# A change to a kernel

A Trainium2 kernel in Tile for eight cores. Each change is traced through the code before it is run; then its result is given, and at the end why.

## The inputs

From the reference program:

~~~python
kernel_name = 'mk_adj_preln_d2_adj_512_5e125e'
~~~

The reference program's inputs, by name, type and shape, before any split over the cores:

~~~text
x: bfloat16 [128, 128, 512]
adj: bfloat16 [128, 128, 128]
L0_gnn_W1: bfloat16 [1024, 512]
L0_gnn_b1: bfloat16 [1024]
L0_gnn_gamma: bfloat16 [1024]
L0_gnn_beta: bfloat16 [1024]
L0_gnn_W2: bfloat16 [512, 1024]
L0_gnn_b2: bfloat16 [512]
L1_gnn_W: bfloat16 [512, 1024]
~~~

## The kernel

This version passes the check below.

~~~python
from contextlib import ExitStack
import concourse.bass as bass
from concourse import mybir
from concourse.libnrt import get_dma_mask_from_physical, logical_to_physical_core_id
from concourse.masks import make_identity
BF = mybir.dt.bfloat16
F32 = mybir.dt.float32
ALU = mybir.AluOpType
ACTF = mybir.ActivationFunctionType
AX = mybir.AxisListType
ENG = mybir.EngineType
P = 128
NB = 16
NP = NB // 2
D = 512
DH = 1024
KD = D // P
KH = DH // P
NARMS = 256
ND = 12
NF = 13
OPEN = 7
NT = OPEN - 1
def input_shard_spec():
    return {
        "x": (("core_a", "core_b", "hbm"), None, None),
        "adj": (("core_a", "core_b", "hbm"), None, None),
    }
def kernel(tc, ins, outs):
    with ExitStack() as es:
        _kernel(tc, ins, outs, es)
def _kernel(tc, ins, outs, es):
    nc = tc.nc
    x, adj = ins["x"], ins["adj"]
    W1, b1 = ins["L0_gnn_W1"], ins["L0_gnn_b1"]
    gamma, beta = ins["L0_gnn_gamma"], ins["L0_gnn_beta"]
    W2, b2, W = ins["L0_gnn_W2"], ins["L0_gnn_b2"], ins["L1_gnn_W"]
    out = outs[0]
    def pool(name, bufs, space=None):
        kw = {} if space is None else {"space": space}
        return es.enter_context(tc.tile_pool(name=name, bufs=bufs, **kw))
    PS = bass.MemoryType.PSUM
    const = pool("const", 1)
    landp = pool("land", 1)
    dramp = pool("landd", 1, bass.MemoryType.DRAM)
    sp_ = pool("setup", 1)
    gp = pool("gp", 3)
    bp = pool("bp", 4)
    sm = pool("small", 4)
    pab = pool("pab", 2, PS)
    pc = pool("pc", 1, PS)
    pst = pool("pst", 1, PS)
    pye = pool("pye", 2, PS)
    pd = pool("pd", 2, PS)
    land = [dramp.tile([7, P, D], BF, name=f"land{n}") for n in range(ND)]
    land += [None if n == ND else landp.tile([P, 7, D], BF, name=f"land{n}") for n in range(ND, NB)]
    chunks = [(0, 2), (2, 2), (4, 2), (6, 2), (8, 4), (12, 4)]
    xchunks = [(0, 2), (2, 2), (4, 2), (6, 2), (8, 8)]
    SMALL = 4
    chunk_of = {b: ci for ci, (s, n) in enumerate(chunks) for b in range(s, s + n)}
    xchunk_of = {b: ci for ci, (s, n) in enumerate(xchunks) for b in range(s, s + n)}
    adjs = [sp_.tile([P, n, P], BF, name=f"adj{ci}") for ci, (s, n) in enumerate(chunks)]
    wbs = [sp_.tile([P, n, P], BF, name=f"wb{ci}") for ci, (s, n) in enumerate(chunks)]
    xs = [sp_.tile([P, n, D], BF, name=f"x{ci}") for ci, (s, n) in enumerate(xchunks)]
    def x_of(i):
        ci = xchunk_of[i]
        return xs[ci][:, i - xchunks[ci][0], :]
    def load_adj(ci, eng):
        s, n = chunks[ci]
        eng.dma_start(out=adjs[ci][:], in_=adj[s:s + n, :, :].rearrange("n c e -> c n e"))
    def load_wb(ci, eng):
        s, n = chunks[ci]
        eng.dma_start(out=wbs[ci][:], in_=adj[s:s + n, 0, :].partition_broadcast(P))
    def load_x(ci, eng):
        s, n = xchunks[ci]
        eng.dma_start(out=xs[ci][:], in_=x[s:s + n, :, :].rearrange("n c d -> c n d"))
    w1t = const.tile([P, KD, DH], BF, name="w1t")
    w2t = landp.tile([P, KH, D], BF, tag="w2t", name="w2t")
    wt = const.tile([P, KH, D], BF, name="wt")
    vec = const.tile([24, P], BF, name="vec")
    b2b = const.tile([P, D], BF, name="b2b")
    ident = const.tile([P, P], BF, name="ident")
    eps = const.tile([P, 1], F32, name="eps")
    ones = const.tile([P, P], BF, name="ones")
    warm = const.tile([P, 1], F32, name="warm")
    idle = const.tile([P, D], BF, name="idle")
    def fill(n):
        ps = pc.tile([P, D], F32, tag="c", name="warmps")
        for _ in range(n):
            nc.tensor.matmul(ps[:], lhsT=idle[:, 0:P], rhs=idle[:], start=True, stop=True)
    def begin():
        load_adj(0, nc.sync)
        load_wb(0, nc.scalar)
        load_x(0, nc.sync)
        nc.sync.dma_start(out=vec[0:8, :], in_=b1[:].rearrange("(k p) -> k p", p=P))
        nc.scalar.dma_start(out=vec[8:16, :], in_=gamma[:].rearrange("(k p) -> k p", p=P))
        make_identity(nc, ident[:])
        nc.gpsimd.dma_start(out=vec[16:24, :], in_=beta[:].rearrange("(k p) -> k p", p=P))
        nc.sync.dma_start_transpose(out=w1t[:, :, 0:DH // 2], in_=W1[0:DH // 2, :])
        load_adj(1, nc.sync)
        load_wb(1, nc.sync)
        load_x(1, nc.sync)
        nc.sync.dma_start_transpose(out=w1t[:, :, DH // 2:DH], in_=W1[DH // 2:DH, :])
        load_x(2, nc.sync)
        nc.sync.dma_start_transpose(out=w2t[:], in_=W2[:, :])
        load_adj(2, nc.sync)
        load_wb(2, nc.sync)
        load_x(3, nc.sync)
        load_adj(3, nc.sync)
        load_wb(3, nc.sync)
        nc.sync.dma_start(out=b2b[:], in_=b2[:].partition_broadcast(P))
        nc.sync.dma_start_transpose(out=wt[:], in_=W[:, :])
        load_adj(4, nc.sync)
        load_wb(4, nc.sync)
        load_x(4, nc.sync)
        load_adj(5, nc.sync)
        load_wb(5, nc.sync)
        nc.vector.memset(idle[:], 0.0)
        nc.vector.memset(ones[:], 1.0)
        nc.vector.memset(eps[:], 1e-5)
        nc.scalar.activation(warm[:], eps[:], ACTF.Sqrt)
    vcol = const.tile([P, 24], F32, name="vcol")
    gbcol = const.tile([P, KH, 2], BF, name="gbcol")
    wdiag = const.tile([P, 2, KD, P], BF, name="wdiag")
    w2c = const.tile([P, KH, D], BF, name="w2c")
    wmean = const.tile([P, D], F32, name="wmean")
    wsum = const.tile([P, 2, KD], F32, name="wsum")
    bw2 = const.tile([P, D], F32, name="bw2")
    def prep_vec():
        vps = pd.tile([P, 24], BF, tag="d", name="vps")
        nc.tensor.transpose(vps[:], vec[:], ident[0:24, 0:24])
        nc.vector.tensor_copy(vcol[:], vps[:])
        nc.vector.tensor_scalar(out=gbcol[:, :, 0], in0=vcol[:, 8:16], scalar1=1.0 / DH, scalar2=None, op0=ALU.mult)
        nc.vector.tensor_copy(gbcol[:, :, 1], vcol[:, 16:24])
    def prep_sums():
        bps = pye.tile([P, KD, 2], F32, tag="ye", name="bps")
        for o in range(KD):
            for k in range(KH):
                nc.tensor.matmul(bps[:, o, :], lhsT=w2t[:, k, o * P:(o + 1) * P], rhs=gbcol[:, k, :],
                                 start=(k == 0), stop=(k == KH - 1))
        st["bps"] = bps
    def g_diag(j):
        if j == 0:
            nc.vector.tensor_copy(wsum[:], st["bps"][:].rearrange("p o j -> p j o"))
            yield
        for o in range(KD):
            if j == 0:
                nc.vector.tensor_scalar(out=wdiag[:, j, o, :], in0=ident[:], scalar1=wsum[:, j, o:o + 1], scalar2=None, op0=ALU.mult)
            else:
                nc.vector.tensor_scalar(out=wdiag[:, j, o, :], in0=ident[:], scalar1=wsum[:, j, o:o + 1], scalar2=None, op0=ALU.mult)
            yield
    def prep_row(j):
        ps = pc.tile([P, D], F32, tag="c", name="mps") if j == 0 else pye.tile([P, D], F32, tag="ye", name="b2ps")
        nc.tensor.matmul(ps[:], lhsT=ones[:], rhs=wdiag[:, j, :, :], start=True, stop=True)
        nc.scalar.copy((bw2 if j else wmean)[:], ps[:])
    w2gs = {}
    def prep_w2g(ks):
        for k in ks:
            w2g = gp.tile([P, D], BF, tag="w2g", name="w2g", bufs=5)
            nc.vector.tensor_scalar(out=w2g[:], in0=w2t[:, k, :], scalar1=vcol[:, 8 + k:9 + k], scalar2=None, op0=ALU.mult)
            w2gs[k] = w2g
    def prep_w2c(ks):
        for k in ks:
            if k in w2gs:
                nc.gpsimd.tensor_tensor(out=w2c[:, k, :], in0=w2gs[k][:], in1=wmean[:], op=ALU.subtract)
            else:
                nc.vector.scalar_tensor_tensor(out=w2c[:, k, :], in0=w2t[:, k, :], scalar=vcol[:, 8 + k:9 + k], in1=wmean[:],
                                               op0=ALU.mult, op1=ALU.subtract)
    st = {}
    def setup_h(ci):
        s, n = chunks[ci]
        T = lambda nm: sp_.tile([P, n, P], BF, name=f"{nm}{ci}")
        H, HT, HDT = T("H"), T("HT"), T("HDT")
        nc.vector.tensor_scalar(out=H[:], in0=adjs[ci][:], scalar1=0.0, scalar2=None, op0=ALU.not_equal)
        if ci >= SMALL:
            nc.sync.dma_start_transpose(out=HT[:], in_=H[:].rearrange("p n e -> p (n e)"))
        st["h", ci] = H
        st["c", ci] = (HT, HDT)
    def setup_ht(ci):
        s, n = chunks[ci]
        ps_, tag = (pab, "ab") if ci == 1 else (pd, "d")
        hps = ps_.tile([P, n, P], BF, tag=tag, name="hps")
        for b in range(n):
            nc.tensor.transpose(hps[:, b, :], st["h", ci][:, b, :], ident[:])
        nc.scalar.copy(st["c", ci][0][:], hps[:])
    def row_sums(dst, src, n):
        for b in range(n):
            junk = sm.tile([P, P], BF, tag="junk", name="junk")
            nc.scalar.activation(junk[:], src[:, b, :], ACTF.Copy, accum_out=dst[:, b:b + 1])
    def g_dn(ci):
        s, n = chunks[ci]
        wb, H = wbs[ci], st["h", ci]
        (nc.gpsimd if ci in (1, 4, 5) else nc.vector).tensor_tensor(out=wb[:], in0=H[:], in1=wb[:], op=ALU.mult)
        yield
        dn = sp_.tile([P, n], F32, name=f"dn{ci}")
        if ci in (1, 2):
            row_sums(dn, wb, n)
        else:
            nc.vector.tensor_reduce(out=dn[:], in_=wb[:], axis=AX.X, op=ALU.add)
        yield
        dr = sp_.tile([P, n], F32, name=f"dr{ci}")
        nc.vector.tensor_scalar(out=dr[:], in0=dn[:], scalar1=1e-30, scalar2=None, op0=ALU.max)
        yield
        nc.vector.reciprocal(dr[:], dr[:])
        yield
        nc.vector.scalar_tensor_tensor(out=dn[:], in0=dn[:], scalar=0.0, in1=dr[:], op0=ALU.is_gt, op1=ALU.mult)
        yield
        for b in range(n):
            if ci >= SMALL or ci == 0:
                nc.scalar.activation(wb[:, b, :], H[:, b, :], ACTF.Copy, scale=dn[:, b:b + 1])
            else:
                nc.vector.tensor_scalar(out=wb[:, b, :], in0=H[:, b, :], scalar1=dn[:, b:b + 1], scalar2=None, op0=ALU.mult)
        if ci >= SMALL:
            nc.sync.dma_start_transpose(out=st["c", ci][1][:], in_=wb[:].rearrange("p n e -> p (n e)"))
        yield
    def setup_be(ci):
        s, n = chunks[ci]
        H = st["h", ci]
        bps = pst.tile([P, n], F32, tag="s", name="beps")
        for b in range(n):
            nc.tensor.matmul(bps[:, b:b + 1], lhsT=H[:, b, :], rhs=ones[:, 0:1], start=True, stop=True)
        st["beps", ci] = bps
    def g_be(ci):
        s, n = chunks[ci]
        be = sp_.tile([P, n], F32, name=f"be{ci}")
        nc.vector.tensor_scalar(out=be[:], in0=st["beps", ci][:], scalar1=1.0, scalar2=None, op0=ALU.max)
        yield
        nc.vector.reciprocal(be[:], be[:])
        st["be", ci] = be
        yield
    def setup_hdt(ci):
        if ci < SMALL:
            s, n = chunks[ci]
            dps = pd.tile([P, n, P], BF, tag="d", name="hdps")
            for b in range(n):
                nc.tensor.transpose(dps[:, b, :], wbs[ci][:, b, :], ident[:])
            st["hd", ci] = dps
    def setup_hd(ci):
        s, n = chunks[ci]
        HDT, be = st["c", ci][1], st["be", ci]
        src = st["hd", ci] if ci < SMALL else HDT
        if ci == 0:
            for b in range(n):
                nc.scalar.activation(HDT[:, b, :], src[:, b, :], ACTF.Copy, scale=be[:, b:b + 1])
        elif ci < SMALL:
            for b in range(n):
                nc.vector.tensor_scalar(out=HDT[:, b, :], in0=src[:, b, :], scalar1=be[:, b:b + 1], scalar2=None, op0=ALU.mult)
        else:
            nc.gpsimd.tensor_tensor(out=HDT[:], in0=HDT[:], in1=be[:].unsqueeze(2).to_broadcast([P, n, P]), op=ALU.mult)
    def g_an(ci):
        s, n = chunks[ci]
        at = adjs[ci]
        dg = sp_.tile([P, n], F32, name=f"dg{ci}")
        if ci < 2 or ci == 5:
            row_sums(dg, at, n)
        else:
            nc.vector.tensor_reduce(out=dg[:], in_=at[:], axis=AX.X, op=ALU.add)
        yield
        nc.vector.tensor_scalar(out=dg[:], in0=dg[:], scalar1=1e-6, scalar2=None, op0=ALU.max)
        yield
        nc.vector.reciprocal(dg[:], dg[:])
        yield
        anT = sp_.tile([P, n, P], BF, name=f"anT{ci}")
        st["an", ci] = anT
        if ci < SMALL:
            for b in range(n):
                nc.scalar.activation(at[:, b, :], at[:, b, :], ACTF.Copy, scale=dg[:, b:b + 1])
        else:
            nc.gpsimd.tensor_tensor(out=at[:], in0=at[:], in1=dg[:].unsqueeze(2).to_broadcast([P, n, P]), op=ALU.mult)
        if ci:
            nc.sync.dma_start_transpose(out=anT[:], in_=at[:].rearrange("p n e -> p (n e)"))
        yield
    def setup_ant(ci):
        s, n = chunks[ci]
        nps = pd.tile([P, n, P], BF, tag="d", name="nps")
        for b in range(n):
            nc.tensor.transpose(nps[:, b, :], adjs[ci][:, b, :], ident[:])
        nc.scalar.copy(st["an", ci][:], nps[:])
    def weave(*gens):
        gens = list(gens)
        while gens:
            for g in list(gens):
                if next(g, gens) is gens:
                    gens.remove(g)
    def steps(g, n):
        for _ in range(n):
            next(g, None)
    def ln_sqrt(mv, n, tag):
        sd = sm.tile([P, n], F32, tag=f"sd{tag}", name="sd")
        nc.scalar.activation(sd[:], mv[:, :, 1], ACTF.Sqrt, bias=eps[:])
        return mv, sd
    def ln_coef(mvsd, n, tag):
        mv, sd = mvsd
        rs = sm.tile([P, n], F32, tag=f"rs{tag}", name="rs")
        nc.vector.reciprocal(rs[:], sd[:])
        nm = sm.tile([P, n], F32, tag=f"nm{tag}", name="nm")
        nc.vector.scalar_tensor_tensor(out=nm[:], in0=mv[:, :, 0], scalar=-1.0, in1=rs[:], op0=ALU.mult, op1=ALU.mult)
        return rs, nm
    def g_ln(p):
        mv = sm.tile([P, 2, 2], F32, tag="mv1", name="mv1")
        bss = []
        for b in range(2):
            bs = sm.tile([P, 6], F32, tag="bs1", name="bs1")
            nc.vector.bn_stats(out=bs[:], in_=x_of(2 * p + b))
            bss.append(bs)
            yield
        for b in range(2):
            nc.vector.bn_aggr(out=mv[:, b, :], in_=bss[b][:])
            st["mv", p] = mv
            yield
    def ln_sd(p):
        st["mv", p] = ln_sqrt(st["mv", p], 2, "a")
    def ln1_h(p, both=False):
        rs, nm = ln_coef(st["mv", p], 2, "a")
        h = gp.tile([P, 2, D], BF, tag="h", name="h", bufs=5)
        for b in range(2):
            if b and both:
                nc.vector.tensor_scalar(out=h[:, b, :], in0=x_of(2 * p + b), scalar1=rs[:, b:b + 1], scalar2=nm[:, b:b + 1],
                                        op0=ALU.mult, op1=ALU.add)
                nc.vector.tensor_scalar(out=h[:, b, :], in0=h[:, b, :], scalar1=0.0, scalar2=None, op0=ALU.max)
            else:
                nc.scalar.activation(h[:, b, :], x_of(2 * p + b), ACTF.Relu, bias=nm[:, b:b + 1], scale=rs[:, b:b + 1])
        st["h", p, 0] = h
    def resid(p, bs=(0, 1)):
        h = st["h", p, 0]
        for b in bs:
            t = x_of(2 * p + b)
            nc.gpsimd.tensor_tensor(out=t, in0=t, in1=b2b[:], op=ALU.add)
            nc.gpsimd.tensor_tensor(out=t, in0=t, in1=h[:, b, :], op=ALU.add)
    def stage_g(p, evac=None):
        ci = chunk_of[2 * p]
        o = 2 * p - chunks[ci][0]
        HT, HDT = st["c", ci]
        ps_, tag = (pye, "ye") if p < 4 else (pst, "s")
        aps = ps_.tile([P, 2, P], F32, tag=tag, name="aps")
        for b in range(2):
            nc.tensor.matmul(aps[:, b, :], lhsT=HT[:, o + b, :], rhs=HDT[:, o + b, :], start=True, stop=True)
        AT = gp.tile([P, 2, P], BF, tag="AT", name="AT", bufs=5)
        (evac or nc.scalar.copy)(AT[:], aps[:])
        st["AT", p] = AT
    def stage_a(p, act=False):
        h, AT = st["h", p, 0], st["AT", p]
        aht = gp.tile([P, KD, 2 * P], BF, tag="aht", name="aht")
        for k2 in range(KD // 2):
            ps = pd.tile([P, 2, 2, P], F32, tag="d", name="psa")
            for kk in range(2):
                k = 2 * k2 + kk
                for b in range(2):
                    nc.tensor.matmul(ps[:, kk, b, :], lhsT=h[:, b, k * P:(k + 1) * P], rhs=AT[:, b, :], start=True, stop=True)
            (nc.scalar.copy if k2 or act else nc.vector.tensor_copy)(aht[:, 2 * k2:2 * k2 + 2, :], ps[:].rearrange("p k b c -> p k (b c)"))
        st["aht", p] = aht
    def stage_b(p, half, quarters=(0, 1), late=None):
        aht = st["aht", p]
        if half == 0 and quarters[0] == 0:
            st["r", p] = gp.tile([P, 2, KH, 2 * P], BF, tag="r", name="r")
        r = st["r", p]
        for m2 in [2 * half + j for j in quarters]:
            ps = pab.tile([P, 2, 2 * P], F32, tag="ab", name="psb")
            for mm in range(2):
                m = 2 * m2 + mm
                for k in range(KD):
                    nc.tensor.matmul(ps[:, mm, :], lhsT=w1t[:, k, m * P:(m + 1) * P], rhs=aht[:, k, :], start=(k == 0), stop=(k == KD - 1))
            def evac(ps=ps, m2=m2):
                for mm in range(2):
                    m = 2 * m2 + mm
                    nc.scalar.activation(r[:, 0, m, :], ps[:, mm, :], ACTF.Relu, bias=vcol[:, m:m + 1])
            if late is None:
                evac()
            else:
                late.append(evac)
    def g_tree(p, half):
        r = st["r", p]
        s0, s1, s2 = half * 4, half * 4 + 2, half * 4 + 4
        nc.vector.tensor_tensor(out=r[:, 1, s0:s2, :], in0=r[:, 0, s0:s2, :], in1=r[:, 0, s0:s2, :], op=ALU.mult)
        yield
        t2 = gp.tile([P, 2, 2, 2 * P], BF, tag="t2", name="t2", bufs=2)
        nc.vector.tensor_tensor(out=t2[:], in0=r[:, :, s0:s1, :], in1=r[:, :, s1:s2, :], op=ALU.add)
        yield
        th = gp.tile([P, 2, 2 * P], BF, tag=f"th{half}", name="th", bufs=2)
        nc.vector.tensor_tensor(out=th[:], in0=t2[:, :, 0, :], in1=t2[:, :, 1, :], op=ALU.add)
        st["th", p, half] = th
        yield
    def square(p, half, act=False):
        r = st["r", p]
        if act:
            nc.scalar.activation(r[:, 1, half * 4:half * 4 + 4, :], r[:, 0, half * 4:half * 4 + 4, :], ACTF.Square)
            return
        nc.gpsimd.tensor_tensor(out=r[:, 1, half * 4:half * 4 + 4, :], in0=r[:, 0, half * 4:half * 4 + 4, :],
                                in1=r[:, 0, half * 4:half * 4 + 4, :], op=ALU.mult)
    def stats(p):
        sps = pst.tile([P, 2, 2], F32, tag="s", name="sps")
        r = st["r", p]
        ths = [st.get(("th", p, half)) for half in range(2)]
        for j in range(2):
            for b in range(2):
                cols = slice(b * P, (b + 1) * P)
                parts = [r[:, j, k, cols] for k in range(KH)] if ths[0] is None else [th[:, j, cols] for th in ths]
                for k, lhsT in enumerate(parts):
                    nc.tensor.matmul(sps[:, j, b:b + 1], lhsT=lhsT, rhs=ones[:, 0:1], start=(k == 0), stop=(k == len(parts) - 1))
        st["sps", p] = sps
    def g_w2c(ks):
        for k in ks:
            prep_w2c([k])
            yield
    def g_rstd(p):
        sps = st["sps", p]
        m = sm.tile([P, 2, 2], F32, tag="m", name="m")
        nc.vector.tensor_scalar(out=m[:], in0=sps[:], scalar1=1.0 / DH, scalar2=None, op0=ALU.mult)
        yield
        v = sm.tile([P, 2], F32, tag="v", name="v")
        nc.vector.tensor_tensor(out=v[:], in0=m[:, 0, :], in1=m[:, 0, :], op=ALU.mult)
        yield
        nc.vector.tensor_tensor(out=v[:], in0=m[:, 1, :], in1=v[:], op=ALU.subtract)
        yield
        nc.vector.tensor_scalar(out=v[:], in0=v[:], scalar1=0.0, scalar2=None, op0=ALU.max)
        sd = sm.tile([P, 2], F32, tag="sdc", name="sdc")
        nc.scalar.activation(sd[:], v[:], ACTF.Sqrt, bias=eps[:])
        yield
        rs = sm.tile([P, 2], F32, tag="rsc", name="rsc")
        nc.vector.reciprocal(rs[:], sd[:])
        st["rs", p] = rs
        yield
    def stage_c(i, mid=None, late=None):
        p, b = divmod(i, 2)
        r = st["r", p]
        cps = pc.tile([P, D], F32, tag="c", name="cps")
        for k in range(KH):
            nc.tensor.matmul(cps[:], lhsT=r[:, 0, k, b * P:(b + 1) * P], rhs=w2c[:, k, :], start=(k == 0), stop=(k == KH - 1))
            if k == 4 and mid is not None:
                mid()
        def evac():
            rs = st["rs", p]
            xw = bp.tile([P, D], BF, tag="xw", name="xw", bufs=3)
            nc.vector.scalar_tensor_tensor(out=xw[:], in0=cps[:], scalar=rs[:, b:b + 1], in1=bw2[:], op0=ALU.mult, op1=ALU.add)
            st["xw", i] = xw
        if late is None:
            evac()
        else:
            late.append(evac)
    def stage_y(i, late=None, n=0):
        p, b = divmod(i, 2)
        AT, xw = st["AT", p], st["xw", i]
        yps = pye.tile([P, D], F32, tag="ye", name="yps")
        nc.tensor.matmul(yps[:], lhsT=AT[:, b, :], rhs=xw[:], start=True, stop=True)
        def g_rest():
            x1 = bp.tile([P, D], F32, tag="x1", name="x1")
            nc.vector.tensor_tensor(out=x1[:], in0=yps[:], in1=x_of(i), op=ALU.add)
            bs = sm.tile([P, 6], F32, tag="bs2", name="bs2")
            yield
            nc.vector.bn_stats(out=bs[:], in_=x1[:])
            mv = sm.tile([P, 1, 2], F32, tag="mv2", name="mv2")
            nc.vector.bn_aggr(out=mv[:, 0, :], in_=bs[:])
            st["x1", i], st["mv2", i] = x1, mv
        rest = g_rest()
        if late is None:
            weave(rest)
        else:
            steps(rest, n)
            late.append(lambda: weave(rest))
    def stage_sd(i):
        st["mv2", i] = ln_sqrt(st["mv2", i], 1, "b")
    def stage_h2(i):
        x1 = st["x1", i]
        rs, nm = ln_coef(st["mv2", i], 1, "b")
        h2 = bp.tile([P, D], BF, tag="h2", name="h2", bufs=3)
        if i < NB - 1:
            nc.scalar.activation(h2[:], x1[:], ACTF.Relu, bias=nm[:], scale=rs[:])
        else:
            other = bp.tile([P, D // 2], BF, tag="h2b", name="h2b", bufs=1)
            nc.scalar.activation(h2[:, 0:D // 2], x1[:, 0:D // 2], ACTF.Relu, bias=nm[:], scale=rs[:])
            nc.vector.tensor_scalar(out=other[:], in0=x1[:, D // 2:D], scalar1=rs[:], scalar2=nm[:], op0=ALU.mult, op1=ALU.add)
            nc.vector.tensor_scalar(out=other[:], in0=other[:], scalar1=0.0, scalar2=None, op0=ALU.max)
            st["h2b"] = other
        st["h2", i] = h2
        if i < NT:
            h2T = bp.tile([P, KD, P], BF, tag="h2T", name="h2T", bufs=3)
            nc.sync.dma_start_transpose(out=h2T[:], in_=h2[:])
            st["h2T", i] = h2T
    def stage_d(i):
        ci = chunk_of[i]
        o = i - chunks[ci][0]
        anT = st["an", ci]
        h2 = st["h2", i]
        if i < NT:
            dps = pd.tile([P, KD, P], F32, tag="d", name="dpsa")
            for k in range(KD):
                nc.tensor.matmul(dps[:, k, :], lhsT=h2[:, k * P:(k + 1) * P], rhs=anT[:, o, :], start=True, stop=True)
            cata = bp.tile([P, KD, P], BF, tag="cata", name="cata", bufs=3)
            nc.scalar.copy(cata[:], dps[:])
            st["cat", i] = (st["h2T", i], cata)
            return
        cat = bp.tile([P, KD, 2, P], BF, tag="cat", name="cat", bufs=3) if i < NB - 1 else None
        for k2 in range(KD // 2 if i < NB - 1 else 0):
            dps = pd.tile([P, 2, 2, P], F32, tag="d", name="dps")
            for kk in range(2):
                k = 2 * k2 + kk
                nc.tensor.matmul(dps[:, kk, 0, :], lhsT=h2[:, k * P:(k + 1) * P], rhs=ident[:], start=True, stop=True)
                nc.tensor.matmul(dps[:, kk, 1, :], lhsT=h2[:, k * P:(k + 1) * P], rhs=anT[:, o, :], start=True, stop=True)
            nc.scalar.copy(cat[:, 2 * k2:2 * k2 + 2, :, :], dps[:])
        if i == NB - 1:
            for k in range(KD):
                ps_, tag = ((pd, "d"), (pye, "ye"))[k % 2]
                dps = ps_.tile([P, 2, P], F32, tag=tag, name="dpsk")
                lhsT = h2[:, k * P:(k + 1) * P] if k < KD // 2 else st["h2b"][:, (k - KD // 2) * P:(k - KD // 2 + 1) * P]
                nc.tensor.matmul(dps[:, 0, :], lhsT=lhsT, rhs=ident[:], start=True, stop=True)
                nc.tensor.matmul(dps[:, 1, :], lhsT=lhsT, rhs=anT[:, o, :], start=True, stop=True)
                catk = bp.tile([P, 2, P], BF, tag=f"cat{k}", name="catk", bufs=1)
                (nc.vector.tensor_copy if k % 2 else nc.scalar.copy)(catk[:], dps[:])
                st["catk", k] = catk
        st["cat", i] = cat
    def own(i, ob, c0, c1, eng=nc.scalar):
        eng.dma_start(out=out[i, :, c0:c1], in_=ob[:])
    def stage_e(i, mid=None, between=None, before=None):
        cat, x1 = st["cat", i], st["x1", i]
        cols = ((0, D // 2), (D // 2, D)) if i >= NF else ((0, D),)
        late = i >= NF
        for piece, (c0, c1) in enumerate(cols):
            ops = (pab if late else pye).tile([P, c1 - c0], F32, tag="ab" if late else "ye", name="ops")
            for j in range(KH):
                k, half = divmod(j, 2)
                if i < NT:
                    lhsT = cat[half][:, k, :]
                else:
                    lhsT = cat[:, k, half, :] if cat is not None else st["catk", k][:, half, :]
                nc.tensor.matmul(ops[:], lhsT=lhsT, rhs=wt[:, half * KD + k, c0:c1], start=(j == 0), stop=(j == KH - 1))
                if piece and j == 3 and between is not None:
                    between()
            if c1 < D and before is not None:
                before()
            ob = bp.tile([P, c1 - c0], BF, tag="ob" if c1 - c0 == D else "obp", name="ob", bufs=NF if c1 - c0 == D else 2 * (NB - NF))
            nc.vector.scalar_tensor_tensor(out=ob[:], in0=ops[:], scalar=0.0, in1=x1[:, c0:c1], op0=ALU.max, op1=ALU.add)
            if c1 < D and mid is not None:
                mid()
            pending.append((i, ob, c0, c1))
            if coll:
                flush()
            if i == NB - 1:
                own(i, ob, c0, c1)
            elif i <= OPEN - 3:
                own(i, ob, c0, c1, nc.sync)
            elif i == NB - 2:
                st.setdefault("own", []).append((i, ob, c0, c1))
    out_r = out[:, :, :].rearrange("(r n) c d -> n r c d", r=8)
    def send(n, ob, c0, c1, cc):
        sem = cc.sems[n if c0 == 0 else NB + n - NF]
        for arm in tc.SwitchCoreId([ENG.Pool, ENG.SP], n=NARMS):
            lg = arm.logical
            rank = lg % 8
            phys = lambda r: logical_to_physical_core_id(lg - rank + r, arm.node_id_4, trn_type="TRN2")
            root = phys(0)
            if rank == 0:
                if n == 0:
                    cc.wait_entry_barrier(synchronizes=[])
                total = sum(bin(get_dma_mask_from_physical(phys(r), root)).count("1") for r in range(1, 8))
                if OPEN - 3 < n < NB - 2:
                    nc.sync.dma_start(out=out[n, :, c0:c1], in_=ob[:])
                if n < ND:
                    src, dst = [t.rearrange("r (a b) d -> a r (b d)", b=8) for t in (land[n][:], out_r[n, 1:8, :, :])]
                else:
                    src, dst = land[n][:, :, c0:c1], out_r[n, 1:8, :, c0:c1].rearrange("r c d -> c r d")
                cc.wait_inc(sem, total, acquire=[src])
                nc.sync.dma_start(out=dst, in_=src)
            else:
                dst = land[n][rank - 1, :, :] if n < ND else land[n][:, rank - 1, c0:c1]
                mask = get_dma_mask_from_physical(phys(rank), root)
                engines = bin(mask).count("1")
                done = cc.sems[2 * NB - NF + (engines < 16)]
                cc.remote_dma(dst, ob[:], remote_sem=sem, pid=root % 8, routing_id=arm.pa.rid,
                              dma_engine_mask=mask, local_sem=done)
                cc.wait_inc(done, engines, acquire_for_writing=[ob[:]],
                            block_collective=n == NB - 1 and c1 == D)
    coll, pending = {}, []
    def flush():
        for piece in pending:
            send(*piece, coll["cc"])
        pending.clear()
    def open_cc():
        land[ND] = landp.tile([P, KH, D], BF, tag="w2t", name=f"land{ND}")[:, 0:7, :]
        coll["cc"] = es.enter_context(tc.collective(replica_groups=[list(range(8))], shared_outs=[t[:] for t in land], sems=2 * NB - NF + 2))
    def slot(i, early=None, ahead=False):
        p, b = divmod(i, 2)
        q = p + 2
        hook = (early or {}).get
        call = lambda name: [f() for f in hook(name, [])]
        if b == 0 and q < NP and not ahead:
            stage_a(q)
        if i:
            stage_h2(i - 1)
        if b == 1 and q + 1 < NP:
            ln1_h(q + 1)
        call("start")
        (hook("xw") or (lambda: stage_c(i)))()
        call("c")
        gens = []
        if b == 1 and p + 1 < NP:
            stats(p + 1)
            gens.append(g_rstd(p + 1))
            steps(gens[0], 4)
        if b == 1 and q < NP and i > 1:
            gens.insert(0, g_tree(q, 0))
        elif b == 0 and 2 < q - 1 < NP:
            gens.append(g_tree(q - 1, 1))
        if b == 0 and q + 1 < NP:
            gens.append(g_ln(q + 1))
        weave(*gens)
        if i >= 2:
            stage_e(i - 2)
        elif q < NP:
            stage_b(q, b, (0,))
        call("e")
        if b == 1 and q + 1 < NP:
            stage_g(q + 1)
        stage_y(i)
        call("y")
        if i >= 1:
            stage_d(i - 1)
        if q < NP and i >= 2 and not ahead:
            stage_b(q, b, (0,))
        call("b")
        stage_sd(i)
        if b == 0 and q + 1 < NP:
            ln_sd(q + 1)
        call("sd")
        if q < NP and not ahead:
            stage_b(q, b, (1,))
        if b == 1 and p > 0 and q + 1 < NP:
            resid(q + 1)
        call("end")
    with tc.manual_schedule(engines={ENG.PE, ENG.DVE, ENG.Activation}):
        with tc.manual_schedule(engines={ENG.Pool, ENG.SP}):
            begin()
            fill(5)
            setup_h(0)
            setup_ht(0)
            dn, ln = g_dn(0), g_ln(0)
            steps(dn, 2)
            setup_be(0)
            fill(4)
            weave(dn, g_be(0))
            setup_hdt(0)
            fill(1)
            weave(ln)
            setup_hd(0)
            ln_sd(0)
            stage_g(0)
            fill(2)
            ln1_h(0, both=True)
            setup_h(1)
            dn, ln = g_dn(1), g_ln(1)
            steps(dn, 1)
            prep_vec()
            fill(3)
            stage_a(0)
            steps(dn, 1)
            setup_ht(1)
            setup_be(1)
            steps(ln, 1)
            weave(dn, g_be(1))
            steps(ln, 1)
            late = []
            stage_b(0, 0, (0,))
            stage_b(0, 0, (1,), late)
            weave(ln)
            ln_sd(1)
            late.pop()()
            square(0, 0)
            setup_hdt(1)
            setup_hd(1)
            stage_b(0, 1, (0,), late)
            ln1_h(1, both=True)
            stage_g(1, evac=nc.vector.tensor_copy)
            late.pop()()
            stage_b(0, 1, (1,), late)
            ln = g_ln(2)
            steps(ln, 1)
            stage_a(1)
            late.pop()()
            steps(ln, 1)
            setup_h(2)
            dn2, diag = g_dn(2), g_diag(0)
            steps(dn2, 2)
            prep_sums()
            square(0, 1)
            weave(diag)
            stage_b(1, 0, (0,))
            setup_ht(2)
            setup_be(2)
            weave(dn2, g_be(2))
            weave(ln)
            ln_sd(2)
            prep_w2g([4])
            stage_b(1, 0, (1,))
            prep_row(0)
            setup_hdt(2)
            setup_hd(2)
            ln1_h(2, both=True)
            stage_b(1, 1, (0,), late)
            stage_g(2, evac=nc.vector.tensor_copy)
            late.pop()()
            stage_b(1, 1, (1,), late)
            prep_w2g([5])
            prep_w2c([4, 5])
            setup_h(3)
            an0, an1, an2, an3, dn3, dn4, dn5 = g_an(0), g_an(1), g_an(2), g_an(3), g_dn(3), g_dn(4), g_dn(5)
            prep_w2g([6, 7])
            prep_w2c([6, 7])
            stage_a(2)
            late.pop()()
            prep_w2g([3])
            prep_w2c([3])
            stats(0)
            stage_b(2, 0, (0,))
            rstd, diag = g_rstd(0), g_diag(1)
            for g in (g_w2c([0, 1, 2]), diag):
                for _ in range(3):
                    steps(rstd, 1)
                    steps(g, 1)
                    if g is diag:
                        break
            resid(0, (0,))
            square(1, 0)
            square(1, 1)
            resid(0, (1,))
            setup_ht(3)
            setup_be(3)
            stage_b(2, 0, (1,))
            steps(dn3, 1)
            weave(diag)
            weave(rstd)
            steps(dn3, 1)
            steps(an0, 1)
            stage_b(2, 1, (0,))
            stage_c(0, mid=lambda: prep_row(1), late=late)
            weave(dn3, g_be(3))
            weave(an0)
            ln = g_ln(3)
            steps(ln, 1)
            late.pop()()
            weave(ln)
            ln_sd(3)
            setup_hdt(3)
            setup_hd(3)
            setup_h(4)
            steps(dn4, 1)
            resid(1)
            square(2, 0)
            ln1_h(3, both=True)
            stage_b(2, 1, (1,), late)
            stage_y(0, late, 1)
            stage_c(1, mid=lambda: stage_g(3))
            for f in late[::-1]:
                f()
            late.clear()
            stage_a(3, act=True)
            stage_sd(0)
            stats(1)
            stage_y(1, late, 0)
            setup_ant(0)
            stage_h2(0)
            late.pop()()
            stage_b(3, 0, (0,))
            stage_c(2, mid=lambda: stage_d(0), late=late)
            stage_b(3, 0, (1,), late)
            weave(g_rstd(1))
            stage_sd(1)
            steps(dn4, 1)
            steps(an1, 1)
            slot(2, dict(xw=late.pop(0), c=[lambda: late.pop()(), lambda: weave(dn4, an1)], e=[lambda: setup_be(4)], y=[lambda: weave(g_be(4))], b=[lambda: square(2, 1, act=True)],
                         end=[lambda: setup_hd(4), lambda: setup_h(5), lambda: steps(dn5, 1), lambda: steps(an2, 1), lambda: resid(2), lambda: resid(3)]), ahead=True)
            an4, an5 = g_an(4), g_an(5)
            hooks = {3: dict(end=[lambda: weave(an2), lambda: steps(dn5, 1)]),
                     4: dict(c=[lambda: weave(dn5)], e=[lambda: setup_be(5)], y=[lambda: weave(g_be(5))],
                             end=[lambda: setup_hd(5), lambda: steps(an3, 1)]),
                     5: dict(c=[lambda: weave(an3)], b=[lambda: steps(an5, 1)], sd=[lambda: steps(an4, 1)], end=[lambda: weave(an4)]),
                     6: dict(c=[lambda: weave(an5)])}
            for i in range(3, OPEN):
                slot(i, hooks.get(i))
            done = sm.tile([P, 4], BF, tag="done", name="done", bufs=1)
            for j, t in enumerate([st["h2T", NT - 1][:, 0, 0:1], st["h2T", NT - 2][:, 0, 0:1], st["h2T", NT - 3][:, 0, 0:1], st["an", 5][:, 0, 0:1]]):
                nc.gpsimd.tensor_copy(done[:, j:j + 1], t)
        open_cc()
        flush()
        for i in range(OPEN, NB - 1):
            slot(i)
        stage_h2(NB - 2)
        stage_c(NB - 1)
        def mid():
            stage_y(NB - 1)
            stage_d(NB - 2)
        stage_e(NB - 3, mid=mid)
        stage_sd(NB - 1)
        stage_e(NB - 2, before=lambda: stage_h2(NB - 1), between=lambda: stage_d(NB - 1))
        for piece in st["own"]:
            own(*piece)
        stage_e(NB - 1)
~~~

## The check

Each version is built for the chip and then run in the instruction-level simulator with its race detector on. The run must end, and the outputs must be finite and agree with the reference within bounds. A version can fail by a data race, a semaphore race, a deadlock, NaN or inf, wrong values, a read of memory that it has not written, or a refusal by the build. The simulator fills memory that was never written with NaN and refuses most reads of bytes that still belong to an earlier tile. Tile gives a tile its slot at its first write; tiles of one tag take their slots in the order in which the code first writes them, while other ready work may be reordered; a deadlock over slots is found when the kernel is built.

## Change 1, to the kernel above

~~~diff
--- before.py
+++ after.py
@@ -60,7 +60,7 @@
     chunk_of = {b: ci for ci, (s, n) in enumerate(chunks) for b in range(s, s + n)}
     xchunk_of = {b: ci for ci, (s, n) in enumerate(xchunks) for b in range(s, s + n)}
     adjs = [sp_.tile([P, n, P], BF, name=f"adj{ci}") for ci, (s, n) in enumerate(chunks)]
-    wbs = [sp_.tile([P, n, P], BF, name=f"wb{ci}") for ci, (s, n) in enumerate(chunks)]
+    wbs = [sp_.tile([P, n, P], BF, name=f"wb{ci}") if ci else None for ci, (s, n) in enumerate(chunks)]
     xs = [sp_.tile([P, n, D], BF, name=f"x{ci}") for ci, (s, n) in enumerate(xchunks)]
     def x_of(i):
         ci = xchunk_of[i]
@@ -90,8 +90,8 @@
             nc.tensor.matmul(ps[:], lhsT=idle[:, 0:P], rhs=idle[:], start=True, stop=True)
     def begin():
         load_adj(0, nc.sync)
-        load_wb(0, nc.scalar)
-        load_x(0, nc.sync)
+        for b in range(2):
+            nc.sync.dma_start(out=xs[0][:, b, :], in_=x[b, :, :])
         nc.sync.dma_start(out=vec[0:8, :], in_=b1[:].rearrange("(k p) -> k p", p=P))
         nc.scalar.dma_start(out=vec[8:16, :], in_=gamma[:].rearrange("(k p) -> k p", p=P))
         make_identity(nc, ident[:])
@@ -327,6 +327,51 @@
             t = x_of(2 * p + b)
             nc.gpsimd.tensor_tensor(out=t, in0=t, in1=b2b[:], op=ALU.add)
             nc.gpsimd.tensor_tensor(out=t, in0=t, in1=h[:, b, :], op=ALU.add)
+    def setup_first(ln):
+        H = st["h", 0]
+        HT, HB = st["c", 0]
+        T = lambda nm, dt: sp_.tile([P, 2], dt, name=nm)
+        wcol, be, dr, dn = T("wcol", BF), T("be0", F32), T("dr0", F32), T("dn0", F32)
+        sums = pst.tile([P, 3, 2], F32, tag="s", name="sums0")
+        for b in range(2):
+            nc.tensor.matmul(sums[:, 0, b:b + 1], lhsT=adjs[0][0:1, b, :], rhs=ones[0:1, 0:1], start=True, stop=True)
+        nc.vector.tensor_copy(wcol[:], sums[:, 0, :])
+        hps = pd.tile([P, 2, P], BF, tag="d", name="hps")
+        for b in range(2):
+            nc.tensor.transpose(hps[:, b, :], H[:, b, :], ident[:])
+        for b in range(2):
+            nc.tensor.matmul(sums[:, 1, b:b + 1], lhsT=H[:, b, :], rhs=ones[:, 0:1], start=True, stop=True)
+        nc.scalar.copy(HT[:], hps[:])
+        fill(1)
+        steps(ln, 1)
+        nc.vector.tensor_scalar(out=be[:], in0=sums[:, 1, :], scalar1=1.0, scalar2=None, op0=ALU.max)
+        nc.vector.reciprocal(be[:], be[:])
+        for b in range(2):
+            nc.scalar.activation(HB[:, b, :], hps[:, b, :], ACTF.Copy, scale=be[:, b:b + 1])
+        steps(ln, 1)
+        for b in range(2):
+            nc.tensor.matmul(sums[:, 2, b:b + 1], lhsT=HT[:, b, :], rhs=wcol[:, b:b + 1], start=True, stop=True)
+        fill(1)
+        aps = pye.tile([P, 2, P], F32, tag="ye", name="aps")
+        for b in range(2):
+            nc.tensor.matmul(aps[:, b, :], lhsT=HB[:, b, :], rhs=HT[:, b, :], start=True, stop=True)
+        nc.vector.tensor_scalar(out=dr[:], in0=sums[:, 2, :], scalar1=1e-30, scalar2=None, op0=ALU.max)
+        steps(ln, 1)
+        nc.vector.reciprocal(dr[:], dr[:])
+        weave(ln)
+        ln_sd(0)
+        nc.vector.scalar_tensor_tensor(out=dn[:], in0=sums[:, 2, :], scalar=0.0, in1=dr[:], op0=ALU.is_gt, op1=ALU.mult)
+        diag = sp_.tile([P, 2, P], BF, name="diag0")
+        for b in range(2):
+            nc.vector.tensor_scalar(out=diag[:, b, :], in0=ident[:], scalar1=dn[:, b:b + 1], scalar2=None, op0=ALU.mult)
+        fill(2)
+        row = pd.tile([P, 2, P], F32, tag="d", name="row0")
+        nc.tensor.matmul(row[:], lhsT=ones[:], rhs=diag[:], start=True, stop=True)
+        AT = gp.tile([P, 2, P], BF, tag="AT", name="AT", bufs=5)
+        st["AT", 0] = AT
+        def scale():
+            nc.vector.tensor_tensor(out=AT[:], in0=aps[:], in1=row[:], op=ALU.mult)
+        st["scale"] = scale
     def stage_g(p, evac=None):
         ci = chunk_of[2 * p]
         o = 2 * p - chunks[ci][0]
@@ -631,25 +676,15 @@
             begin()
             fill(5)
             setup_h(0)
-            setup_ht(0)
-            dn, ln = g_dn(0), g_ln(0)
-            steps(dn, 2)
-            setup_be(0)
-            fill(4)
-            weave(dn, g_be(0))
-            setup_hdt(0)
-            fill(1)
-            weave(ln)
-            setup_hd(0)
-            ln_sd(0)
-            stage_g(0)
-            fill(2)
+            ln = g_ln(0)
+            setup_first(ln)
             ln1_h(0, both=True)
+            st["scale"]()
             setup_h(1)
             dn, ln = g_dn(1), g_ln(1)
             steps(dn, 1)
             prep_vec()
-            fill(3)
+            fill(1)
             stage_a(0)
             steps(dn, 1)
             setup_ht(1)
~~~

### Trace

1. The hunks in the diff's order.
   - `wbs[0]` becomes `None`, so one [128,2,128] bf16 tile (512 B per partition) goes.
   - In `begin`, `load_wb(0, nc.scalar)` goes, and `load_x(0)` becomes two DMAs into `xs[0][:, b, :]`.
   - New `setup_first` adds `wcol`, `be0`, `dr0`, `dn0` and `diag0` in `setup`. It also adds `sums0` (pst "s"), `hps` and `row0` (pd "d"), `aps` (pye "ye"), `AT` (gp) and the closure `scale`.
   - The opening schedule drops `setup_ht/g_dn/setup_be/setup_hdt/setup_hd/stage_g` for chunk 0, calls `setup_first(ln)`, `ln1_h(0)` and `scale`, and cuts one `fill(3)` to `fill(1)`.

2. Does anything still read `wbs[0]`? Its readers are `load_wb`, `g_dn` and `setup_hdt`. The remaining calls use ci = 1 to 5. `st["be",0]`, `st["beps",0]` and `st["hd",0]` were read only by the removed calls. `stage_g` is now called for p = 1, 2, 3 and then from slots, so `st["AT",0]` comes only from `setup_first`. `g_an(0)` and `setup_ant(0)` read `adjs[0]`, which is still loaded. No missing name.

3. The x loads: `xs[0][:, b, :]` is [128,512] and `x[b, :, :]` is [128,512], for b = 0 and 1. Both halves are written before `bn_stats` reads `x_of(0)` and `x_of(1)`, and Tile places the waits on the DMA semaphores. Closed.

4. The w column: `lhsT=adjs[0][0:1, b, :]` is K=1, M=128, and `rhs=ones[0:1, 0:1]` is N=1, giving out[e,0] = adj[b,0,e]. The old `wb` broadcast was `adj[s:s+n, 0, :]`, the same row. `ones` is memset in `begin` before this code. The copy to `wcol` goes from fp32 PSUM to bf16 SBUF and is exact, since the source was bf16.

5. `sums` lies in one bank with three column pairs. Does a later `start=True` damage an earlier pair? By the Trainium skill's PSUM page, the flag clears bits and not data, and every group here is a single matmul. Pair 0 survives, and so do pairs 1 and 2. Between PE writes and DVE reads of the bank, Tile's bank tracking orders them. The K=1 writes use the same row tile for both b, and the K=128 writes of pair 1 come after the DVE copy of pair 0. No collision.

6. The algebra. HT[e,c] = H[c,e]. Pair 1 is the sum over c of H[c,e], clamped at 1 and inverted into `be`. HB[e,c] = H[c,e]·be[e], written into the `HDT` tile by ACT straight from `hps`. Pair 2 is sum_e H[c,e]·w[e], which is the old `dn`. aps[c1,c2] = sum_e H[c1,e]·be[e]·H[c2,e]. The old product carried an extra dn[c2]. `row` is ones-transposed times diag, so row[any,c2] = dn[c2], and `aps*row` is the old AT up to rounding. The formula is right.

7. The generator: `g_ln(0)` has four yields. The first two `steps` do the two `bn_stats`, the third does `bn_aggr` b=0, and `weave` does b=1. `st["mv",0]` is complete before `ln_sd(0)`. Closed.

8. Slots. pd has 2: `hps`, `row0`, then `vps` third, which needs `hps` released. Its last reader is the ACT activation b=1, issued earlier. The fourth pd tile needs `row0`, read last by `scale()`, which the order puts before `prep_vec`. pst "s" has 1: `sums0` is last read by the `dn` instruction, before `beps` for chunk 1. pye has 2: `aps` is last read by `scale()`, ahead of later "ye" tiles. pc "c" serves only the fills here, which have no reader. No cycle appears among the engines: DVE waits on PE for pair 2, PE waits on ACT for HT and on DVE for `wcol`, and each of those is issued earlier.

9. SBUF: −512 B for `wb0`, +512 B for `diag0`, and `wcol` as one small padded tile. `dn0`, `dr0` and `be0` existed before under the same names, and their old creators are no longer called. Growth is negligible.

10. Operands of the new DVE instructions, one by one. `tensor_copy(wcol, sums)` has one PSUM input. Both `tensor_scalar` on `sums` have one. `scalar_tensor_tensor(out=dn, in0=sums[:, 2, :], in1=dr)` has one PSUM and one SBUF. `diag` reads `ident` with a pointer scalar in SBUF. Then `nc.vector.tensor_tensor(out=AT[:], in0=aps[:], in1=row[:], op=ALU.mult)`: `aps` is from pye and `row` from pd, both PSUM pools. Is a second PSUM tensor input allowed? The Trainium skill's PSUM page says a VectorE instruction may take at most one tensor input from PSUM, and that the chip reads the second as zeros without reporting an error. Neither operand is a pointer scalar, so the exemption does not apply. Nothing copies `row` or `aps` to SBUF in between.

11. Do the other two-input instructions share this shape? `stage_y` adds `yps` (PSUM) and `x_of(i)` (SBUF); `stage_c` uses `cps` with `bw2` in SBUF; `stage_e` uses `ops` with `x1` in SBUF. The new multiply is the only instruction here with two PSUM tensor inputs.

12. Weighing. Data flow, slots, bank order and algebra all close. The one fault is the multiply in `scale()`, an operand combination the hardware rule excludes, present on every schedule. If the builder holds to the rule, the kernel is refused before it runs. If nothing checks it and the chip's behaviour is followed, `AT` for pair 0 would be all zeros and outputs 0 and 1 wrong. If the simulator simply multiplies, it would pass. An illegal operand is met first at the build, so a refusal is the forecast, with some doubt about where the rule is enforced.

Verdict before the run: the build refuses it (chance of passing: 20 in 100).

### Result

The version was refused by the build.

~~~text
AssertionError: tensor_tensor: in0 and in1 cannot both be in PSUM; an instruction reads at most one non-scalar input from PSUM (copy one to SBUF first)
~~~

## Trying a fix

Step 10 found it: the message's in0 is `aps[:]` from pye and its in1 is `row[:]` from pd, in the `tensor_tensor` of `scale()`. One must reach SBUF first. `row` suits: it holds only bf16 values, and `diag` is free once its matmul has read it.

~~~diff
--- before.py
+++ after.py
@@ -368,8 +368,9 @@
         row = pd.tile([P, 2, P], F32, tag="d", name="row0")
         nc.tensor.matmul(row[:], lhsT=ones[:], rhs=diag[:], start=True, stop=True)
+        nc.scalar.copy(diag[:], row[:])
         AT = gp.tile([P, 2, P], BF, tag="AT", name="AT", bufs=5)
         st["AT", 0] = AT
         def scale():
-            nc.vector.tensor_tensor(out=AT[:], in0=aps[:], in1=row[:], op=ALU.mult)
+            nc.vector.tensor_tensor(out=AT[:], in0=aps[:], in1=diag[:], op=ALU.mult)
         st["scale"] = scale
     def stage_g(p, evac=None):
~~~

The multiply now has one PSUM input and one SBUF input. The copy waits for the matmul that reads `diag`, and the multiply waits for the copy, so the overwrite is ordered. Each column of `row` sums one bf16 value and zeros, so the copy is exact, and no tile is added. What remains is a second fault that the refusal hid, perhaps in the K=1 matmuls or in the slots; both trace clean. Chance of passing: 88 in 100.

The patched version passed the check.

The run confirms that with `diag` as `in1` the build accepts the multiply and the outputs agree with the reference; the patched version was not run on a chip. The patch cures the fault and adds no tile. It adds an ACT copy, so the Relu that `ln1_h(0, both=True)` places on ACT now queues behind the `row` matmul, an overlap given up. No other place needs mending.

## Why change 1 failed

A VectorE instruction reads at most one non-scalar input from PSUM. The message states this, and the Trainium skill's PSUM page gives the same limit. It is a property of the operands, so no schedule or timing matters.

The old opening needed no such multiply. It put the `dn` factor into `wbs[0]` and the `be` factor into `HDT` before `stage_g`, whose product was only copied out by `nc.scalar.copy`. The change moves the `dn` factor after the product.

On a chip. The build refuses this version, so no program exists and nothing reaches a chip.

The trace in hindsight. Step 10 decided it, by taking each new VectorE operand back to its pool and applying the one-PSUM-input limit. Step 11 rightly sets `stage_y`, `stage_c` and `stage_e` apart: each pairs one PSUM tile with an SBUF tile.

The result settles the doubt of step 12: the builder enforces the limit.

To carry over. When a scale factor is moved from before a matmul to after it, trace both tensor inputs of the new VectorE multiply to their pools: at most one of them may lie in PSUM. A pointer scalar does not count.
